# A change to a kernel

A Trainium2 kernel in Tile for eight cores. Each change is traced through the code before it is run; then its result is given, and at the end why.

## The inputs

From the reference program:

~~~python
kernel_name = 'mk_perceiver_d1_seqx_r2_ba9054'
~~~

The reference program's inputs, by name, type and shape, before any split over the cores:

~~~text
x: bfloat16 [64, 32, 512]
ctx_1024: bfloat16 [64, 257, 512]
mask_Bx1x1xS2_fk0: bfloat16 [64, 1, 1, 257]
L0_xattn_Wq: bfloat16 [512, 512]
L0_xattn_bq: bfloat16 [512]
L0_xattn_Wk: bfloat16 [512, 512]
L0_xattn_bk: bfloat16 [512]
L0_xattn_Wv: bfloat16 [512, 512]
L0_xattn_bv: bfloat16 [512]
L0_xattn_Wo: bfloat16 [512, 512]
L0_xattn_bo: bfloat16 [512]
L0_attn_in_proj_w: bfloat16 [512, 2048]
L0_attn_conv_w: bfloat16 [1024, 1, 4]
L0_attn_conv_b: bfloat16 [1024]
L0_attn_x_proj_w: bfloat16 [1024, 33]
L0_attn_dt_w: bfloat16 [1024]
L0_attn_dt_b: bfloat16 [1024]
L0_attn_A_log: bfloat16 [1024, 16]
L0_attn_D: bfloat16 [1024]
L0_attn_out_proj_w: bfloat16 [1024, 512]
L0_ffn_w1: bfloat16 [2048, 512]
L0_ffn_b1: bfloat16 [2048]
L0_ffn_w2: bfloat16 [512, 2048]
L0_ffn_b2: bfloat16 [512]
~~~

## The kernel

This version passes the check below.

~~~python
import ml_dtypes
import numpy as np
import concourse.bass as bass
import concourse.tile as tile
from concourse import mybir
AF = mybir.ActivationFunctionType
OP = mybir.AluOpType
AX = mybir.AxisListType
BF = mybir.dt.bfloat16
F32 = mybir.dt.float32
PSUM = bass.MemoryType.PSUM
DRAM = bass.MemoryType.DRAM
R = 8
NB = 8
T = 32
D = 512
KEYS = 257
G = 4
E = 1024
N = 16
FT = 16
MAGIC = 12582912.0
EPS_LN = 1e-5
EPS_Q = 1e-8
ALL = ("core_a", "core_b", "hbm")
def input_shard_spec():
    return {
        "x": (ALL, None, None),
        "ctx_1024": (ALL, None, None),
        "mask_Bx1x1xS2_fk0": (ALL, None, None, None),
        "L0_ffn_w1": (ALL, None),
        "L0_ffn_w2": (ALL, None),
    }
def _tables():
    p = np.arange(128)
    t_of, b_of = p // 8, p % 8
    qb = p // 16
    ident = np.eye(128)
    bmask = (b_of[:, None] == qb[None, :]).astype(np.float32)
    tsel = (t_of[:, None] == np.arange(16)[None, :]).astype(np.float32)
    tselx = np.repeat(tsel, 128, axis=1)
    cpos = np.zeros((128, 16, 16, 8))
    for t in range(16):
        cpos[:, t, t, :] = (qb[:, None] == np.arange(8)[None, :])
    a = np.concatenate([ident, bmask, tsel], axis=1)
    b = np.concatenate([tselx, cpos.reshape(128, 2048)], axis=1)
    return a.astype(ml_dtypes.bfloat16), b.astype(ml_dtypes.bfloat16)
def kernel(tc, ins, outs):
    nc = tc.nc
    PE, V, S, P, SY = nc.tensor, nc.vector, nc.scalar, nc.gpsimd, nc.sync
    out = outs[0]
    tab_a_np, tab_b_np = _tables()
    tab_a = nc.inline_tensor(tab_a_np, name="tab_a")
    tab_b = nc.inline_tensor(tab_b_np, name="tab_b")
    groups = [list(range(R))]
    cst = tc.tile_pool(name="cst", bufs=1)
    dr = tc.tile_pool(name="dr", bufs=1, space=DRAM)
    with cst as c, dr as dp:
        ta = c.tile([128, 272], BF, name="ta")
        ident, bmask, tsel = ta[:, 0:128], ta[:, 128:256], ta[:, 256:272]
        identf = c.tile([128, 128], F32, name="identf")
        onesf = c.tile([128, 128], F32, name="onesf")
        onesb = c.tile([1, 128], BF, name="onesb")
        x_sb = c.tile([128, 2, D], BF, name="x_sb")
        x2 = c.tile([128, 2, D], F32, name="x2")
        x3 = c.tile([128, 2, D], F32, name="x3")
        eps_t = c.tile([128, 2], F32, name="eps_t")
        wg = c.tile([128, R, 2048], BF, name="wg")
        wsg = c.tile([128, R, 66], F32, name="wsg")
        wsmine = c.tile([128, 66], F32, name="wsmine")
        mxs = c.tile([128, 8], F32, name="mxs")
        mxg = c.tile([128, R, 1], F32, name="mxg")
        mxg2 = c.tile([128, R, 1], F32, name="mxg2")
        res = c.tile([128, 2, D], BF, name="res")
        resg0 = c.tile([128, R, D], BF, name="resg0")
        resg1 = c.tile([128, R, D], BF, name="resg1")
        win = c.tile([128, 4, 2 * E], BF, name="win")
        wout = c.tile([128, 8, D], BF, name="wout")
        wxp = c.tile([128, 8, 33], BF, name="wxp")
        cw = c.tile([128, 8, 4], BF, name="cw")
        cwf = c.tile([128, 8, 4], F32, name="cwf")
        cb = c.tile([8, 128], BF, name="cb")
        cbT = c.tile([128, 8], F32, name="cbT")
        cdiag = c.tile([128, 8, 4, 128], BF, name="cdiag")
        dtw = c.tile([128, E], BF, name="dtw")
        dtb = c.tile([128, E], BF, name="dtb")
        Dbc = c.tile([128, E], BF, name="Dbc")
        Abc = c.tile([128, E], BF, name="Abc")
        al = c.tile([128, 8, N], BF, name="al")
        V.memset(onesf[:], 1.0)
        V.memset(onesb[:], 1.0)
        V.memset(eps_t[:, 0:1], EPS_LN)
        V.memset(eps_t[:, 1:2], -0.5)
        SY.dma_start(out=ta[:], in_=tab_a[:, :])
        SY.dma_start(out=x_sb[:], in_=ins["x"][:, :, :].rearrange("b (a t) d -> t b a d", a=2))
        with tc.collective(
            replica_groups=groups,
            shared_outs=[wg[:], wsg[:], mxg[:], mxg2[:], resg0[:], resg1[:]],
            sems=5,
        ) as cc:
            sem_w, sem_m1, sem_m2, sem_r0, sem_r1 = cc.sems
            def layernorm(pool, src, stats, dst, ai):
                V.bn_stats(stats[:, 0:6], src)
                V.bn_aggr(stats[:, 6:8], stats[:, 0:6])
                P.tensor_tensor(stats[:, 7:8], stats[:, 7:8], eps_t[:, 0:1], OP.add)
                P.tensor_tensor(stats[:, 7:8], stats[:, 7:8], eps_t[:, 1:2], OP.pow)
                V.tensor_scalar(dst, src, stats[:, 6:7], stats[:, 7:8], OP.subtract, OP.mult)
            with (
                tc.tile_pool(name="att", bufs=1) as at,
                tc.tile_pool(name="attw", bufs=2) as aw,
                tc.tile_pool(name="attc", bufs=4) as ac,
                tc.tile_pool(name="atr", bufs=2, space=PSUM) as p_tr,
                tc.tile_pool(name="amm", bufs=2, space=PSUM) as p_mm,
                tc.tile_pool(name="as", bufs=3, space=PSUM) as p_s,
                tc.tile_pool(name="apv", bufs=1, space=PSUM) as p_pv,
            ):
                ctxl = at.tile([8, D], BF, name="ctxl")
                wmine = at.tile([128, 2048], BF, name="wmine")
                KTl = at.tile([128, G, NB], BF, name="KTl")
                ctxTl = at.tile([128, 4, NB], BF, name="ctxTl")
                wq = at.tile([128, 4, D], BF, name="wq", tag="e4")
                wk = at.tile([128, 4, D], BF, name="wk")
                wv = at.tile([128, 4, D], BF, name="wv")
                wo = at.tile([128, 4, D], BF, name="wo")
                bo = at.tile([1, D], BF, name="bo")
                bqkv = at.tile([12, 128], BF, name="bqkv")
                bT = at.tile([128, 12], F32, name="bT")
                Vl = at.tile([8, D], BF, name="Vl")
                Vlms = [at.tile([4, 2, G, 128], BF, name=f"Vlm{i}") for i in range(2)]
                mk = at.tile([128, NB, KEYS], BF, name="mk")
                xn = at.tile([128, 2, D], BF, name="xn", tag="e2")
                xnT = at.tile([128, 4, 256], BF, name="xnT")
                Qb = at.tile([128, NB, G, 4, T], BF, name="Qb")
                OT = at.tile([128, G, 256], BF, name="OT")
                ws = at.tile([128, 12], F32, name="ws")
                dg = at.tile([64, 64], F32, name="dg")
                w_in = lambda k: ins[k][:, :].rearrange("(k p) m -> p k m", p=128)
                c_in = ins["ctx_1024"]
                ctx = {}
                def load_ctx(b):
                    ctx[b] = ac.tile([128, 2, D], BF, name="ctx")
                    (SY if b % 2 else S).dma_start(
                        out=ctx[b][:], in_=c_in[b, 0:256, :].rearrange("(k p) d -> p k d", p=128))
                load_ctx(0)
                load_ctx(1)
                SY.dma_start(out=wq[:], in_=w_in("L0_xattn_Wq"))
                S.dma_start(out=wk[:], in_=w_in("L0_xattn_Wk"))
                SY.dma_start(out=ctxl[:], in_=c_in[:, 256, :])
                S.dma_start(out=wv[:], in_=w_in("L0_xattn_Wv"))
                load_ctx(2)
                load_ctx(3)
                for i, nm in enumerate(("bq", "bk", "bv")):
                    SY.dma_start(out=bqkv[4 * i:4 * i + 4, :],
                                 in_=ins["L0_xattn_" + nm][:].rearrange("(g p) -> g p", p=128))
                SY.dma_start(out=mk[:], in_=ins["mask_Bx1x1xS2_fk0"][:, 0, 0, :].partition_broadcast(128))
                SY.dma_start(out=wo[:], in_=w_in("L0_xattn_Wo"))
                SY.dma_start(out=bo[:], in_=ins["L0_xattn_bo"][None, :])
                SY.dma_start(out=win[:], in_=ins["L0_attn_in_proj_w"][:, :].rearrange("(k p) m -> p k m", p=128))
                S.dma_start(out=wout[:], in_=ins["L0_attn_out_proj_w"][:, :].rearrange("(k p) m -> p k m", p=128))
                SY.dma_start(out=wxp[:], in_=ins["L0_attn_x_proj_w"][:, :].rearrange("(k p) m -> p k m", p=128))
                SY.dma_start(out=cw[:], in_=ins["L0_attn_conv_w"][:, 0, :].rearrange("(k p) m -> p k m", p=128))
                SY.dma_start(out=cb[:], in_=ins["L0_attn_conv_b"][:].rearrange("(k p) -> k p", p=128))
                SY.dma_start(out=al[:], in_=ins["L0_attn_A_log"][:, :].rearrange("(k p) m -> p k m", p=128))
                S.dma_start(out=dtw[:], in_=ins["L0_attn_dt_w"][:].partition_broadcast(128))
                S.dma_start(out=dtb[:], in_=ins["L0_attn_dt_b"][:].partition_broadcast(128))
                S.dma_start(out=Dbc[:], in_=ins["L0_attn_D"][:].partition_broadcast(128))
                P.memset(Qb[:], 0.0)
                for v_ in Vlms:
                    P.memset(v_[:], 0.0)
                V.tensor_copy(identf[:], ident)
                ptb = p_tr.tile([128, 1024], BF, name="tr")
                PE.transpose(ptb[:, 0:12], bqkv[:], ident[0:12, 0:12])
                V.tensor_copy(bT[:], ptb[:, 0:12])
                st = at.tile([128, 2, 8], F32, name="st")
                for a in range(2):
                    layernorm(at, x_sb[:, a], st[:, a], xn[:, a], a)
                pt = p_tr.tile([128, 1024], BF, name="tr")
                for a in range(2):
                    for k in range(4):
                        PE.transpose(pt[:, k * 256 + a * 128:k * 256 + a * 128 + 128],
                                     xn[:, a, k * 128:(k + 1) * 128], ident)
                V.tensor_copy(xnT[:].rearrange("p k t -> p (k t)"), pt[:])
                V.tensor_scalar(bT[:, 0:4], bT[:, 0:4], float(1.0 / np.sqrt(32.0)), None, OP.mult)
                for g in range(G):
                    pq = p_mm.tile([128, 512], F32, name="mm")
                    for k in range(4):
                        PE.matmul(pq[:, 0:256], wq[:, k, g * 128:(g + 1) * 128], xnT[:, k, :],
                                  start=(k == 0), stop=(k == 3))
                    for h in range(4):
                        s = slice(32 * h, 32 * h + 32)
                        o = Qb[s, :, g, h, :]
                        i = pq[s, 0:256].rearrange("p (t b) -> p b t", b=NB)
                        if h % 2:
                            V.tensor_scalar(o, i, float(1.0 / np.sqrt(32.0)), bT[s, g:g + 1], OP.mult, OP.add)
                        else:
                            S.activation(o, i, AF.Identity, bias=bT[s, g:g + 1], scale=float(1.0 / np.sqrt(32.0)))
                pl = p_tr.tile([128, 1024], BF, name="tr")
                for k in range(4):
                    PE.transpose(pl[:, k * 8:k * 8 + 8], ctxl[:, k * 128:(k + 1) * 128], ident[0:8, 0:8])
                V.tensor_copy(ctxTl[:].rearrange("p k b -> p (k b)"), pl[:, 0:32])
                pk = p_mm.tile([128, 512], F32, name="mm")
                for g in range(G):
                    for k in range(4):
                        PE.matmul(pk[:, g * 8:g * 8 + 8], wk[:, k, g * 128:(g + 1) * 128], ctxTl[:, k, :],
                                  start=(k == 0), stop=(k == 3))
                V.tensor_tensor(KTl[:], pk[:, 0:32].rearrange("p (g b) -> p g b", g=G),
                                bT[:, 4:8].unsqueeze(2).to_broadcast([128, G, NB]), OP.add)
                pv = p_mm.tile([128, 512], F32, name="mm")
                for k in range(4):
                    PE.matmul(pv[0:8, :], ctxTl[:, k, :], wv[:, k, :], start=(k == 0), stop=(k == 3))
                V.tensor_copy(Vl[:], pv[0:8, :])
                w1n = at.tile([128, 2, D], BF, name="w1n", tag="e2")
                w2n = at.tile([64, 2048], BF, name="w2n", tag="e4")
                SY.dma_start(out=w1n[:], in_=ins["L0_ffn_w1"][:, :].rearrange("(j p) d -> p j d", p=128))
                SY.dma_start(out=w2n[:], in_=ins["L0_ffn_w2"][:, :])
                def weights_quant():
                    V.tensor_reduce(ws[:, 0:2], w1n[:], AX.X, OP.max, apply_absolute_value=True)
                    V.tensor_reduce(ws[0:64, 2:3], w2n[:], AX.X, OP.max, apply_absolute_value=True)
                    V.memset(ws[64:128, 2:3], 1.0)
                    V.tensor_scalar(ws[:, 3:6], ws[:, 0:3], EPS_Q, float(1.0 / 127.0), OP.max, OP.mult)
                    V.reciprocal(ws[:, 6:9], ws[:, 3:6])
                    V.tensor_copy(wsmine[:, 0:2], ws[:, 3:5])
                    w1f = at.tile([128, 2, D], F32, name="w1f", tag="wf")
                    w1i = at.tile([128, 2, D], BF, name="w1i", tag="wi")
                    for j in range(2):
                        P.tensor_scalar(w1f[:, j], w1n[:, j], ws[:, 6 + j:7 + j], MAGIC, OP.mult, OP.add)
                    P.tensor_scalar(w1f[:], w1f[:], MAGIC + 127.0, MAGIC - 128.0, OP.min, OP.max)
                    P.tensor_scalar(w1i[:], w1f[:], -MAGIC, 1.0, OP.add, OP.mult)
                    p1 = p_tr.tile([128, 1024], BF, name="tr")
                    for j in range(2):
                        for k in range(4):
                            PE.transpose(p1[:, k * 256 + j * 128:k * 256 + j * 128 + 128],
                                         w1i[:, j, k * 128:(k + 1) * 128], ident)
                    V.tensor_copy(wmine[:, 0:1024], p1[:])
                    w2i = at.tile([64, 2048], BF, name="w2i", tag="wi")
                    for j in range(2):
                        s = slice(1024 * j, 1024 * j + 1024)
                        w2f = at.tile([64, 1024], F32, name="w2f", tag="wf")
                        P.tensor_scalar(w2f[:], w2n[:, s], ws[0:64, 8:9], MAGIC, OP.mult, OP.add)
                        P.tensor_scalar(w2f[:], w2f[:], MAGIC + 127.0, MAGIC - 128.0, OP.min, OP.max)
                        P.tensor_scalar(w2i[:, s], w2f[:], -MAGIC, 1.0, OP.add, OP.mult)
                    p2 = p_tr.tile([128, 1024], BF, name="tr")
                    for f in range(FT):
                        PE.transpose(p2[:, f * 64:(f + 1) * 64], w2i[:, f * 128:(f + 1) * 128], ident[0:64, 0:64])
                    V.tensor_copy(wmine[:, 1024:2048], p2[:])
                    V.tensor_scalar(dg[:], identf[0:64, 0:64], ws[0:64, 5:6], None, OP.mult)
                    p3 = p_mm.tile([128, 512], F32, name="mm")
                    PE.matmul(p3[:, 0:64], onesf[0:64, :], dg[:], start=True, stop=True)
                    V.tensor_copy(wsmine[:, 2:66], p3[:, 0:64])
                    inc = cc.remote_dma_broadcast_einops(wg[:], wmine[:], remote_sem=sem_w, repeat="R p f -> S p R f")
                    inc += cc.remote_dma_broadcast_einops(wsg[:], wsmine[:], remote_sem=sem_w, repeat="R p f -> S p R f")
                    cc.wait_inc(sem_w, inc, acquire=[wg[:], wsg[:]])
                def mamba_params():
                    pt = p_tr.tile([128, 1024], BF, name="tr")
                    PE.transpose(pt[:, 0:8], cb[:], ident[0:8, 0:8])
                    V.tensor_copy(cbT[:], pt[:, 0:8])
                    P.tensor_copy(cwf[:], cw[:])
                    for e in range(8):
                        for k in range(4):
                            P.tensor_scalar(cdiag[:, e, k, :], ident, cwf[:, e, k:k + 1], 1.0, OP.mult, OP.mult)
                    alr = at.tile([128, 8, NB, N], BF, name="alr")
                    P.tensor_copy(alr[:], al[:].unsqueeze(2).to_broadcast([128, 8, NB, N]))
                    pt = p_tr.tile([128, 1024], BF, name="tr")
                    for e in range(8):
                        PE.transpose(pt[:, e * 128:(e + 1) * 128], alr[:, e].rearrange("p b n -> p (b n)"), ident)
                    S.activation(Abc[:], pt[:], AF.Exp)
                def attend(b, KT, VV):
                    mkf = aw.tile([128, KEYS], F32, name="mkf")
                    P.tensor_scalar(mkf[:], mk[:, b, :], -1.0e9, 1.0, OP.mult, OP.mult)
                    pt0 = p_tr.tile([128, 1024], BF, name="tr")
                    ptl = p_tr.tile([128, 1024], BF, name="tr")
                    Pb = aw.tile([128, G, KEYS], BF, name="Pb")
                    sm = aw.tile([128, 12], F32, name="sm")
                    for g in range(G):
                        ps = p_s.tile([128, 512], F32, name="s")
                        PE.matmul(ps[:, 0:KEYS], Qb[:, b, g].rearrange("p h t -> p (h t)"), KT[:, g, b % 2, :],
                                  start=True, stop=True)
                        ns = aw.tile([128, KEYS], F32, name="ns")
                        V.tensor_tensor_reduce(ns[:], ps[:, 0:KEYS], mkf[:], -1.0, 3.0e38, OP.add, OP.min,
                                               sm[:, g:g + 1])
                        S.activation(Pb[:, g, :], ns[:], AF.Exp, bias=sm[:, g:g + 1], scale=-1.0,
                                     accum_out=sm[:, 4 + g:5 + g])
                        V.reciprocal(sm[:, 8 + g:9 + g], sm[:, 4 + g:5 + g])
                        P.tensor_scalar(Pb[:, g, :], Pb[:, g, :], sm[:, 8 + g:9 + g], 1.0, OP.mult, OP.mult)
                        for k in range(2):
                            PE.transpose(pt0[:, (k * G + g) * 128:(k * G + g + 1) * 128],
                                         Pb[:, g, k * 128:(k + 1) * 128], ident)
                    PT = aw.tile([128, 2, G, 128], BF, name="PT")
                    V.tensor_copy(PT[:].rearrange("p k g m -> p (k g m)"), pt0[:])
                    PE.transpose(ptl[0:4, 0:128], Pb[:, :, 256], ident)
                    PTl = aw.tile([4, 128], BF, name="PTl")
                    V.tensor_copy(PTl[:], ptl[0:4, 0:128])
                    po = p_pv.tile([128, G, 128], F32, name="pv")
                    for g in range(G):
                        for k in range(2):
                            PE.matmul(po[:, g, :], VV[:, b % 2, k, g * 128:(g + 1) * 128], PT[:, k, g, :],
                                      start=(k == 0), stop=False)
                        PE.matmul(po[:, g, :], Vlms[b // 2 % 2][:, b % 2, g, :], PTl[:], start=False, stop=True)
                    for h in range(4):
                        s = slice(32 * h, 32 * h + 32)
                        V.tensor_tensor(OT[s].rearrange("p g (t b) -> p g t b", b=NB)[:, :, :, b],
                                        po[s, :, 32 * h:32 * h + 32],
                                        bT[s, 8:12].unsqueeze(2).to_broadcast([32, G, T]), OP.add)
                for bp in range(0, NB, 2):
                    ctxT = aw.tile([128, 4, 2, 256], BF, name="ctxT")
                    KT = aw.tile([128, G, 2, KEYS], BF, name="KT")
                    VV = aw.tile([128, 2, 2, D], BF, name="VV")
                    for b in (bp, bp + 1):
                        if b + 2 < NB and b >= 2:
                            load_ctx(b + 2)
                        pc = p_tr.tile([128, 1024], BF, name="tr")
                        for k in range(4):
                            for j in range(2):
                                PE.transpose(pc[:, k * 256 + j * 128:k * 256 + j * 128 + 128],
                                             ctx[b][:, j, k * 128:(k + 1) * 128], ident)
                        V.tensor_copy(ctxT[:, :, b % 2, :], pc[:].rearrange("p (k t) -> p k t", k=4))
                    for g in range(G):
                        pk = p_mm.tile([128, 512], F32, name="mm")
                        for k in range(4):
                            PE.matmul(pk[:], wk[:, k, g * 128:(g + 1) * 128],
                                      ctxT[:, k, :, :].rearrange("p b t -> p (b t)"),
                                      start=(k == 0), stop=(k == 3))
                        S.activation(KT[:, g, :, 0:256], pk[:].rearrange("p (b t) -> p b t", b=2),
                                     AF.Identity, bias=bT[:, 4 + g:5 + g])
                    P.tensor_copy(KT[:, :, :, 256], KTl[:, :, bp:bp + 2])
                    for g in range(G):
                        SY.dma_start(out=Vlms[bp // 2 % 2][g:g + 1, :, g, :], in_=Vl[bp:bp + 2, g * 128:(g + 1) * 128])
                    for b in (bp, bp + 1):
                        for j in range(2):
                            pv = p_mm.tile([128, 512], F32, name="mm")
                            for k in range(4):
                                PE.matmul(pv[:], ctxT[:, k, b % 2, j * 128:(j + 1) * 128], wv[:, k, :],
                                          start=(k == 0), stop=(k == 3))
                            S.activation(VV[:, b % 2, j, :], pv[:], AF.Copy)
                    for b in (bp, bp + 1):
                        attend(b, KT, VV)
                    if bp == 2:
                        weights_quant()
                    if bp == 4:
                        mamba_params()
                for a in range(2):
                    pp = p_mm.tile([128, 512], F32, name="mm")
                    PE.matmul(pp[:], onesb[:], bo[:], start=True, stop=False)
                    for g in range(G):
                        PE.matmul(pp[:], OT[:, g, a * 128:(a + 1) * 128], wo[:, g, :],
                                  start=False, stop=(g == 3))
                    V.tensor_tensor(x2[:, a], pp[:], x_sb[:, a], OP.add)
            with (
                tc.tile_pool(name="mam", bufs=1) as m,
                tc.tile_pool(name="mdA", bufs=3) as mw,
                tc.tile_pool(name="mg", bufs=2) as mg,
            ):
                tb = m.tile([128, 4096], BF, name="tb")
                xn2 = m.tile([128, 2, D], BF, name="xn2")
                xnT2 = m.tile([128, 4, 256], BF, name="xnT2")
                uT = m.tile([128, 8, 24 + 256], BF, name="uT")
                xcT = m.tile([128, 8, 256], BF, name="xcT")
                zs = m.tile([128, 2, E], BF, name="zs")
                bc_ = m.tile([128, 2, 33], F32, name="bc_")
                Bx = m.tile([128, 2, 128], BF, name="Bx")
                Cx = m.tile([128, 2, 128], BF, name="Cx")
                cbd = m.tile([128, 2, 17], F32, name="cbd")
                CT = m.tile([128, 2, 16], BF, name="CT")
                Wd = m.tile([128, 2, 2048], BF, name="Wd")
                Cp = m.tile([128, 2, 2048], BF, name="Cp")
                dt = m.tile([128, 2, E], BF, name="dt")
                dtp = m.tile([128, 2, E], F32, name="dtp")
                dtx = m.tile([128, 2, E], BF, name="dtx")
                xD = m.tile([128, 2, E], BF, name="xD")
                yy = m.tile([128, 2, E], BF, name="yy")
                yT = m.tile([128, 2, 8, 128], BF, name="yT")
                dtd = [dp.tile([16, NB, E], BF, name=f"dtd{a}") for a in range(2)]
                S.dma_start(out=tb[:], in_=tab_b[:, :])
                with (
                    tc.tile_pool(name="mtr", bufs=2, space=PSUM) as p_tr,
                    tc.tile_pool(name="mmm", bufs=4, space=PSUM) as p_mm,
                ):
                    P.memset(uT[:, :, 0:24], 0.0)
                    st = m.tile([128, 2, 8], F32, name="st")
                    for a in range(2):
                        layernorm(m, x2[:, a], st[:, a], xn2[:, a], a)
                    pt = p_tr.tile([128, 1024], BF, name="tr")
                    for a in range(2):
                        for k in range(4):
                            PE.transpose(pt[:, k * 256 + a * 128:k * 256 + a * 128 + 128],
                                         xn2[:, a, k * 128:(k + 1) * 128], ident)
                    V.tensor_copy(xnT2[:].rearrange("p k t -> p (k t)"), pt[:])
                    for e in range(0, 8, 2):
                        pu = p_mm.tile([128, 512], F32, name="mm")
                        for e2 in range(2):
                            for k in range(4):
                                PE.matmul(pu[:, e2 * 256:(e2 + 1) * 256], win[:, k, (e + e2) * 128:(e + e2 + 1) * 128],
                                          xnT2[:, k, :], start=(k == 0), stop=(k == 3))
                        V.tensor_copy(uT[:, e:e + 2, 24:], pu[:].rearrange("p (e t) -> p e t", e=2))
                    for e in range(8):
                        pc = p_mm.tile([128, 512], F32, name="mm")
                        for k in range(4):
                            PE.matmul(pc[:, 0:256], cdiag[:, e, k, :], uT[:, e, k * 8:k * 8 + 256],
                                      start=(k == 0), stop=(k == 3))
                        S.activation(xcT[:, e, :], pc[:, 0:256], AF.Silu, bias=cbT[:, e:e + 1])
                    for a in range(2):
                        for hf in range(2):
                            pz = p_mm.tile([128, 512], F32, name="mm")
                            for k in range(4):
                                PE.matmul(pz[:], xnT2[:, k, a * 128:(a + 1) * 128],
                                          win[:, k, E + hf * 512:E + (hf + 1) * 512], start=(k == 0), stop=(k == 3))
                            S.activation(zs[:, a, hf * 512:(hf + 1) * 512], pz[:], AF.Silu)
                    for a in range(2):
                        px = p_mm.tile([128, 512], F32, name="mm")
                        for e in range(8):
                            PE.matmul(px[:, 0:33], xcT[:, e, a * 128:(a + 1) * 128], wxp[:, e, :],
                                      start=(e == 0), stop=(e == 7))
                        V.tensor_copy(bc_[:, a, :], px[:, 0:33])
                        V.scalar_tensor_tensor(dtp[:, a], dtw[:], bc_[:, a, 32:33], dtb[:], OP.mult, OP.add)
                        S.activation(dt[:, a], dtp[:, a], AF.Softplus)
                        SY.dma_start(out=dtd[a][:].rearrange("t b d -> (t b) d"), in_=dt[:, a])
                        px = p_tr.tile([128, 1024], BF, name="tr")
                        for e in range(8):
                            PE.transpose(px[:, e * 128:(e + 1) * 128], xcT[:, e, a * 128:(a + 1) * 128], ident)
                        V.tensor_tensor(dtx[:, a], dt[:, a], px[:], OP.mult)
                        V.tensor_tensor(xD[:, a], Dbc[:], px[:], OP.mult)
                        V.tensor_tensor(Bx[:, a].rearrange("p (b n) -> p b n", b=NB),
                                        bmask.rearrange("p (b n) -> p b n", b=NB),
                                        bc_[:, a, 0:16].unsqueeze(1).to_broadcast([128, NB, N]), OP.mult)
                        V.tensor_tensor(Wd[:, a].rearrange("p (t m) -> p t m", t=16),
                                        tb[:, 0:2048].rearrange("p (t m) -> p t m", t=16),
                                        Bx[:, a].unsqueeze(1).to_broadcast([128, 16, 128]), OP.mult)
                        V.tensor_tensor(Cx[:, a].rearrange("p (b n) -> p b n", b=NB),
                                        bmask.rearrange("p (b n) -> p b n", b=NB),
                                        bc_[:, a, 16:32].unsqueeze(1).to_broadcast([128, NB, N]), OP.mult)
                        pct = p_mm.tile([128, 512], F32, name="mm")
                        PE.matmul(pct[:, 0:16], Cx[:, a], tsel, start=True, stop=True)
                        V.tensor_copy(CT[:, a], pct[:, 0:16])
                        P.tensor_tensor(Cp[:, a].rearrange("p (t m) -> p t m", t=16),
                                        tb[:, 2048:4096].rearrange("p (t m) -> p t m", t=16),
                                        CT[:, a].unsqueeze(2).to_broadcast([128, 16, 128]), OP.mult)
                        V.tensor_tensor(cbd[:, a, 0:16], bc_[:, a, 0:16], bc_[:, a, 16:32], OP.mult)
                        V.tensor_reduce(cbd[:, a, 16:17], cbd[:, a, 0:16], AX.X, OP.add)
                        V.scalar_tensor_tensor(xD[:, a], dtx[:, a], cbd[:, a, 16:17], xD[:, a], OP.mult, OP.add)
                with (
                    tc.tile_pool(name="mh", bufs=2, space=PSUM) as p_h,
                    tc.tile_pool(name="my", bufs=1, space=PSUM) as p_y,
                    tc.tile_pool(name="mo", bufs=1, space=PSUM) as p_o,
                ):
                    TC = 2
                    dAs = {}
                    def make_dA(t0):
                        a = t0 // 16
                        db = mw.tile([128, TC, E], BF, name="db")
                        src = dtd[a][t0 % 16:t0 % 16 + TC].rearrange("t b d -> b t d")
                        for b in range(NB):
                            (SY if b % 2 else S).dma_start(
                                out=db[b * 16:(b + 1) * 16], in_=src[b].partition_broadcast(16))
                        da = mw.tile([128, TC, E], BF, name="da")
                        for j in range(TC):
                            eng = P if (t0 + j) % 2 else V
                            eng.tensor_tensor(db[:, j], db[:, j], Abc[:], OP.mult)
                        S.activation(da[:], db[:], AF.Exp, scale=-1.0)
                        for j in range(TC):
                            dAs[t0 + j] = da[:, j]
                    make_dA(0)
                    make_dA(2)
                    g_prev = [None, None]
                    h_prev = [None, None]
                    for a in range(2):
                        py = [p_y.tile([128, 512], F32, name=f"y{hf}") for hf in range(2)]
                        for tl in range(16):
                            t = a * 16 + tl
                            if t % TC == 0 and t + 2 * TC < T:
                                make_dA(t + 2 * TC)
                            for hf in range(2):
                                s = slice(hf * 512, (hf + 1) * 512)
                                if t > 0:
                                    g = mg.tile([128, 512], BF, name=f"g{hf}")
                                    V.tensor_tensor(g[:], h_prev[hf][:], dAs[t][:, s], OP.mult)
                                    g_prev[hf] = g
                                if t < T - 1:
                                    ph = p_h.tile([128, 512], F32, name=f"h{hf}")
                                    PE.matmul(ph[:], Wd[:, a, tl * 128:(tl + 1) * 128], dtx[:, a, s],
                                              start=True, stop=(t == 0))
                                    if t > 0:
                                        PE.matmul(ph[:], ident, g[:], start=False, stop=True)
                                    h_prev[hf] = ph
                                if t > 0:
                                    PE.matmul(py[hf][:], Cp[:, a, tl * 128:(tl + 1) * 128], g[:],
                                              start=(t == 1 or tl == 0), stop=(tl == 15))
                        for hf in range(2):
                            s = slice(hf * 512, (hf + 1) * 512)
                            V.tensor_tensor(yy[:, a, s], py[hf][:], xD[:, a, s], OP.add)
                        V.tensor_tensor(yy[:, a], yy[:, a], zs[:, a], OP.mult)
                        pt = p_o.tile([128, 1024], BF, name="yt")
                        for e in range(8):
                            PE.transpose(pt[:, e * 128:(e + 1) * 128], yy[:, a, e * 128:(e + 1) * 128], ident)
                        S.activation(yT[:, a].rearrange("p e t -> p (e t)"), pt[:], AF.Copy)
                        po = p_o.tile([128, 512], F32, name="po")
                        for e in range(8):
                            PE.matmul(po[:], yT[:, a, e, :], wout[:, e, :], start=(e == 0), stop=(e == 7))
                        V.tensor_tensor_reduce(x3[:, a], po[:], x2[:, a], 1.0, -3.0e38, OP.add, OP.max, mxs[:, a:a + 1])
            with (
                tc.tile_pool(name="ffn", bufs=1) as f_,
                tc.tile_pool(name="ftr", bufs=1, space=PSUM) as p_tr,
                tc.tile_pool(name="fsm", bufs=1, space=PSUM) as p_sm,
                tc.tile_pool(name="fmm", bufs=3, space=PSUM) as p_mm,
            ):
                ln3 = f_.tile([128, 2, D], F32, name="ln3")
                xi = f_.tile([128, 2, D], BF, name="xi")
                xiT = f_.tile([128, 4, 256], BF, name="xiT")
                u = f_.tile([128, FT, 256], F32, name="u")
                hi = f_.tile([128, FT, 256], BF, name="hi")
                b1n = f_.tile([16, 128], BF, name="b1n")
                b1 = f_.tile([128, 4, FT], F32, name="b1")
                b2 = f_.tile([128, D], BF, name="b2")
                b2i = f_.tile([128, D], F32, name="b2i")
                sc2 = f_.tile([128, D], F32, name="sc2")
                x3b = f_.tile([128, 2, D], F32, name="x3b")
                row = f_.tile([1, 8], F32, name="row")
                q = f_.tile([128, 8], F32, name="q")
                hm = f_.tile([128, FT + 2], F32, name="hm")
                SY.dma_start(out=b1n[:], in_=ins["L0_ffn_b1"][:].rearrange("(f p) -> f p", p=128))
                SY.dma_start(out=b2[:], in_=ins["L0_ffn_b2"][:].partition_broadcast(128))
                pb = p_tr.tile([128, 1024], BF, name="tr")
                PE.transpose(pb[:, 0:16], b1n[:], ident[0:16, 0:16])
                V.tensor_copy(b1[:, 0, :], pb[:, 0:16])
                sw1 = wsg[:, :, 0:2]
                st = f_.tile([128, 2, 8], F32, name="st")
                for a in range(2):
                    layernorm(f_, x3[:, a], st[:, a], ln3[:, a], a)
                    V.tensor_scalar(mxs[:, 2 + a:3 + a], mxs[:, a:a + 1], st[:, a, 6:7], st[:, a, 7:8],
                                    OP.subtract, OP.mult)
                V.tensor_tensor(mxs[:, 4:5], mxs[:, 2:3], mxs[:, 3:4], OP.max)
                def global_max(src, gathered, sem, dst):
                    inc = cc.remote_dma_broadcast_einops(gathered[:], src, remote_sem=sem, repeat="R p f -> S p R f")
                    cc.wait_inc(sem, inc, acquire=[gathered[:]])
                    V.tensor_reduce(hm[:, FT:FT + 1], gathered[:, :, 0], AX.X, OP.max)
                    ps = p_sm.tile([128, 128], F32, name="sm")
                    PE.transpose(ps[0:1, :], hm[:, FT:FT + 1], identf[:])
                    V.tensor_reduce(row[:, 0:1], ps[0:1, :], AX.X, OP.max)
                    V.tensor_scalar(row[:, 0:1], row[:, 0:1], EPS_Q, float(1.0 / 255.0), OP.max, OP.mult)
                    V.reciprocal(row[:, 1:2], row[:, 0:1])
                    pr = p_sm.tile([128, 128], F32, name="sm")
                    PE.matmul(pr[:, 0:2], onesf[0:1, :], row[:, 0:2], start=True, stop=True)
                    V.tensor_copy(dst, pr[:, 0:2])
                global_max(mxs[:, 4:5], mxg, sem_m1, q[:, 0:2])
                px = p_tr.tile([128, 1024], BF, name="tr")
                for a in range(2):
                    V.tensor_scalar(ln3[:, a], ln3[:, a], q[:, 1:2], MAGIC, OP.mult, OP.add)
                    V.tensor_scalar(ln3[:, a], ln3[:, a], MAGIC, MAGIC + 255.0, OP.max, OP.min)
                    V.tensor_scalar(xi[:, a], ln3[:, a], -MAGIC, None, OP.add)
                    for k in range(4):
                        PE.transpose(px[:, k * 256 + a * 128:k * 256 + a * 128 + 128],
                                     xi[:, a, k * 128:(k + 1) * 128], ident)
                V.tensor_copy(xiT[:].rearrange("p k t -> p (k t)"), px[:])
                b1f = lambda i: b1[:, i, :].rearrange("p (r j) -> p r j", j=2)
                V.tensor_scalar(b1f(1), sw1, q[:, 0:1], None, OP.mult)
                V.reciprocal(b1[:, 2, :], b1[:, 1, :])
                V.tensor_tensor(b1[:, 1, :], b1[:, 0, :], b1[:, 2, :], OP.mult)
                V.tensor_scalar(b1[:, 1, :], b1[:, 1, :], MAGIC, MAGIC, OP.add, OP.subtract)
                V.tensor_tensor(b1f(3), b1f(1), sw1, OP.mult)
                for r in range(R):
                    pm = p_mm.tile([128, 512], F32, name="mm")
                    for j in range(2):
                        for k in range(4):
                            PE.matmul(pm[:, j * 256:(j + 1) * 256],
                                      wg[:, r, k * 256 + j * 128:k * 256 + j * 128 + 128], xiT[:, k, :],
                                      start=(k == 0), stop=(k == 3))
                    for j in range(2):
                        S.activation(u[:, 2 * r + j, :], pm[:, j * 256:(j + 1) * 256], AF.Relu,
                                     bias=b1[:, 3, 2 * r + j:2 * r + j + 1], scale=wsg[:, r, j:j + 1])
                    V.tensor_reduce(hm[:, 2 * r:2 * r + 2], u[:, 2 * r:2 * r + 2, :], AX.X, OP.max)
                V.tensor_reduce(mxs[:, 5:6], hm[:, 0:FT], AX.X, OP.max)
                V.tensor_tensor(mxs[:, 5:6], mxs[:, 5:6], q[:, 0:1], OP.mult)
                global_max(mxs[:, 5:6], mxg2, sem_m2, q[:, 2:4])
                V.tensor_tensor(q[:, 4:5], q[:, 0:1], q[:, 3:4], OP.mult)
                magic = f_.tile([128, 1], F32, name="magic")
                P.memset(magic[:], MAGIC)
                for i in range(4):
                    s = u[:, 4 * i:4 * i + 4, :]
                    V.tensor_scalar(s, s, q[:, 4:5], MAGIC, OP.mult, OP.add)
                    V.tensor_scalar(hi[:, 4 * i:4 * i + 4, :], s, MAGIC + 255.0, MAGIC, OP.min, OP.subtract)
                sw2 = wsg[:, :, 2:66]
                r8 = lambda ap: ap.rearrange("p (r d) -> p r d", r=R)
                V.tensor_scalar(r8(sc2[:]), sw2, q[:, 2:3], None, OP.mult)
                V.reciprocal(b2i[:], sc2[:])
                V.tensor_tensor(b2i[:], b2i[:], b2[:], OP.mult)
                V.tensor_scalar(b2i[:], b2i[:], MAGIC, MAGIC, OP.add, OP.subtract)
                V.tensor_tensor(b2i[:], b2i[:], sc2[:], OP.mult)
                for a in range(2):
                    P.tensor_tensor(x3b[:, a], x3[:, a], b2i[:], OP.add)
                for a in range(2):
                    pm = p_mm.tile([128, 512], F32, name="mm")
                    for f in range(FT):
                        PE.matmul(pm[:], hi[:, f, a * 128:(a + 1) * 128], wg[:, :, 1024 + f * 64:1024 + (f + 1) * 64],
                                  start=(f == 0), stop=(f == FT - 1))
                    V.tensor_tensor(sc2[:] if False else ln3[:, a], pm[:], sc2[:], OP.mult)
                    V.tensor_tensor(res[:, a], ln3[:, a], x3b[:, a], OP.add)
                    rg, sm_ = (resg0, sem_r0) if a == 0 else (resg1, sem_r1)
                    inc = cc.remote_dma_broadcast_einops(rg[:], res[:, a], remote_sem=sm_, repeat="R p f -> S p R f")
                    cc.wait_inc(sm_, inc, acquire=[rg[:]])
        ov = out[:, :, :].rearrange("(r b) (a t) d -> a t b r d", r=R, a=2)
        for a, rg in ((0, resg0), (1, resg1)):
            for r in range(R):
                (SY if r % 2 else S).dma_start(out=ov[a, :, :, r], in_=rg[:, r])
~~~

## The check

Each version is built for the chip and then run in the instruction-level simulator with its race detector on. The run must end, and the outputs must be finite and agree with the reference within bounds. A version can fail by a data race, a semaphore race, a deadlock, NaN or inf, wrong values, a read of memory that it has not written, or a refusal by the build. The simulator fills memory that was never written with NaN and refuses most reads of bytes that still belong to an earlier tile. Tile gives a tile its slot at its first write; tiles of one tag take their slots in the order in which the code first writes them, while other ready work may be reordered; a deadlock over slots is found when the kernel is built.

## Change 1, to the kernel above

~~~diff
--- before.py
+++ after.py
@@ -109,9 +109,9 @@
                 tc.tile_pool(name="att", bufs=1) as at,
                 tc.tile_pool(name="attw", bufs=2) as aw,
                 tc.tile_pool(name="attc", bufs=4) as ac,
-                tc.tile_pool(name="atr", bufs=2, space=PSUM) as p_tr,
+                tc.tile_pool(name="atr", bufs=3, space=PSUM) as p_tr,
                 tc.tile_pool(name="amm", bufs=2, space=PSUM) as p_mm,
-                tc.tile_pool(name="as", bufs=3, space=PSUM) as p_s,
+                tc.tile_pool(name="as", bufs=2, space=PSUM) as p_s,
                 tc.tile_pool(name="apv", bufs=1, space=PSUM) as p_pv,
             ):
                 ctxl = at.tile([8, D], BF, name="ctxl")
@@ -139,31 +139,32 @@
                 ctx = {}
                 def load_ctx(b):
                     ctx[b] = ac.tile([128, 2, D], BF, name="ctx")
-                    (SY if b % 2 else S).dma_start(
+                    SY.dma_start(
                         out=ctx[b][:], in_=c_in[b, 0:256, :].rearrange("(k p) d -> p k d", p=128))
                 load_ctx(0)
+                SY.dma_start(out=wk[:], in_=w_in("L0_xattn_Wk"))
                 load_ctx(1)
-                SY.dma_start(out=wq[:], in_=w_in("L0_xattn_Wq"))
-                S.dma_start(out=wk[:], in_=w_in("L0_xattn_Wk"))
-                SY.dma_start(out=ctxl[:], in_=c_in[:, 256, :])
-                S.dma_start(out=wv[:], in_=w_in("L0_xattn_Wv"))
-                load_ctx(2)
-                load_ctx(3)
+                SY.dma_start(out=wv[:], in_=w_in("L0_xattn_Wv"))
                 for i, nm in enumerate(("bq", "bk", "bv")):
                     SY.dma_start(out=bqkv[4 * i:4 * i + 4, :],
                                  in_=ins["L0_xattn_" + nm][:].rearrange("(g p) -> g p", p=128))
+                SY.dma_start(out=ctxl[:], in_=c_in[:, 256, :])
+                SY.dma_start(out=wq[:], in_=w_in("L0_xattn_Wq"))
                 SY.dma_start(out=mk[:], in_=ins["mask_Bx1x1xS2_fk0"][:, 0, 0, :].partition_broadcast(128))
-                SY.dma_start(out=wo[:], in_=w_in("L0_xattn_Wo"))
-                SY.dma_start(out=bo[:], in_=ins["L0_xattn_bo"][None, :])
-                SY.dma_start(out=win[:], in_=ins["L0_attn_in_proj_w"][:, :].rearrange("(k p) m -> p k m", p=128))
-                S.dma_start(out=wout[:], in_=ins["L0_attn_out_proj_w"][:, :].rearrange("(k p) m -> p k m", p=128))
-                SY.dma_start(out=wxp[:], in_=ins["L0_attn_x_proj_w"][:, :].rearrange("(k p) m -> p k m", p=128))
+                load_ctx(2)
+                load_ctx(3)
                 SY.dma_start(out=cw[:], in_=ins["L0_attn_conv_w"][:, 0, :].rearrange("(k p) m -> p k m", p=128))
                 SY.dma_start(out=cb[:], in_=ins["L0_attn_conv_b"][:].rearrange("(k p) -> k p", p=128))
                 SY.dma_start(out=al[:], in_=ins["L0_attn_A_log"][:, :].rearrange("(k p) m -> p k m", p=128))
-                S.dma_start(out=dtw[:], in_=ins["L0_attn_dt_w"][:].partition_broadcast(128))
-                S.dma_start(out=dtb[:], in_=ins["L0_attn_dt_b"][:].partition_broadcast(128))
-                S.dma_start(out=Dbc[:], in_=ins["L0_attn_D"][:].partition_broadcast(128))
+                SY.dma_start(out=wo[:], in_=w_in("L0_xattn_Wo"))
+                SY.dma_start(out=bo[:], in_=ins["L0_xattn_bo"][None, :])
+                def late_loads():
+                    SY.dma_start(out=win[:], in_=ins["L0_attn_in_proj_w"][:, :].rearrange("(k p) m -> p k m", p=128))
+                    SY.dma_start(out=wxp[:], in_=ins["L0_attn_x_proj_w"][:, :].rearrange("(k p) m -> p k m", p=128))
+                    SY.dma_start(out=dtw[:], in_=ins["L0_attn_dt_w"][:].partition_broadcast(128))
+                    SY.dma_start(out=dtb[:], in_=ins["L0_attn_dt_b"][:].partition_broadcast(128))
+                    SY.dma_start(out=Dbc[:], in_=ins["L0_attn_D"][:].partition_broadcast(128))
+                    SY.dma_start(out=wout[:], in_=ins["L0_attn_out_proj_w"][:, :].rearrange("(k p) m -> p k m", p=128))
                 P.memset(Qb[:], 0.0)
                 for v_ in Vlms:
                     P.memset(v_[:], 0.0)
@@ -220,29 +221,27 @@
                     V.tensor_scalar(ws[:, 3:6], ws[:, 0:3], EPS_Q, float(1.0 / 127.0), OP.max, OP.mult)
                     V.reciprocal(ws[:, 6:9], ws[:, 3:6])
                     V.tensor_copy(wsmine[:, 0:2], ws[:, 3:5])
-                    w1f = at.tile([128, 2, D], F32, name="w1f", tag="wf")
                     w1i = at.tile([128, 2, D], BF, name="w1i", tag="wi")
                     for j in range(2):
-                        P.tensor_scalar(w1f[:, j], w1n[:, j], ws[:, 6 + j:7 + j], MAGIC, OP.mult, OP.add)
-                    P.tensor_scalar(w1f[:], w1f[:], MAGIC + 127.0, MAGIC - 128.0, OP.min, OP.max)
-                    P.tensor_scalar(w1i[:], w1f[:], -MAGIC, 1.0, OP.add, OP.mult)
+                        w1f = at.tile([128, D], F32, name="w1f", tag=f"wf2{j}")
+                        P.tensor_scalar(w1f[:], w1n[:, j], ws[:, 6 + j:7 + j], MAGIC, OP.mult, OP.add)
+                        P.tensor_scalar(w1i[:, j], w1f[:], -MAGIC, 1.0, OP.add, OP.mult)
                     p1 = p_tr.tile([128, 1024], BF, name="tr")
                     for j in range(2):
                         for k in range(4):
                             PE.transpose(p1[:, k * 256 + j * 128:k * 256 + j * 128 + 128],
                                          w1i[:, j, k * 128:(k + 1) * 128], ident)
-                    V.tensor_copy(wmine[:, 0:1024], p1[:])
+                    V.tensor_scalar(wmine[:, 0:1024], p1[:], 127.0, -128.0, OP.min, OP.max)
                     w2i = at.tile([64, 2048], BF, name="w2i", tag="wi")
-                    for j in range(2):
-                        s = slice(1024 * j, 1024 * j + 1024)
-                        w2f = at.tile([64, 1024], F32, name="w2f", tag="wf")
+                    for j in range(4):
+                        s = slice(512 * j, 512 * j + 512)
+                        w2f = at.tile([64, 512], F32, name="w2f", tag=f"wf2{j % 2}")
                         P.tensor_scalar(w2f[:], w2n[:, s], ws[0:64, 8:9], MAGIC, OP.mult, OP.add)
-                        P.tensor_scalar(w2f[:], w2f[:], MAGIC + 127.0, MAGIC - 128.0, OP.min, OP.max)
                         P.tensor_scalar(w2i[:, s], w2f[:], -MAGIC, 1.0, OP.add, OP.mult)
                     p2 = p_tr.tile([128, 1024], BF, name="tr")
                     for f in range(FT):
                         PE.transpose(p2[:, f * 64:(f + 1) * 64], w2i[:, f * 128:(f + 1) * 128], ident[0:64, 0:64])
-                    V.tensor_copy(wmine[:, 1024:2048], p2[:])
+                    V.tensor_scalar(wmine[:, 1024:2048], p2[:], 127.0, -128.0, OP.min, OP.max)
                     V.tensor_scalar(dg[:], identf[0:64, 0:64], ws[0:64, 5:6], None, OP.mult)
                     p3 = p_mm.tile([128, 512], F32, name="mm")
                     PE.matmul(p3[:, 0:64], onesf[0:64, :], dg[:], start=True, stop=True)
@@ -334,10 +333,12 @@
                             S.activation(VV[:, b % 2, j, :], pv[:], AF.Copy)
                     for b in (bp, bp + 1):
                         attend(b, KT, VV)
+                    if bp == 0:
+                        late_loads()
                     if bp == 2:
-                        weights_quant()
-                    if bp == 4:
-                        mamba_params()
+                        with tc.high_priority(-1500):
+                            weights_quant()
+                            mamba_params()
                 for a in range(2):
                     pp = p_mm.tile([128, 512], F32, name="mm")
                     PE.matmul(pp[:], onesb[:], bo[:], start=True, stop=False)
~~~

### Trace

1. Hunks in order.
   - PSUM pools of the attention phase: `atr` 2 to 3, `as` 3 to 2.
   - Loads: every attention load goes to SY and is reordered. Six loads (`win`, `wxp`, `dtw`, `dtb`, `Dbc`, `wout`) move into `late_loads()`.
   - `weights_quant`: `w1f` becomes two [128, 512] F32 tiles with tags `wf20`, `wf21`. `w2f` becomes four [64, 512] F32 tiles on the same two tags. The clamp moves from the fp32 tile to the PSUM evacuation into `wmine`.
   - Main loop: `late_loads()` is called after bp = 0. `weights_quant()` and `mamba_params()` both follow bp = 2 under `tc.high_priority(-1500)`.

2. PSUM space. A "tr" tile is 1024 × 2 B = 2 KiB, one bank. "mm", "s" and "pv" are each 512 × 4 B, one bank. The sum is 3 + 2 + 2 + 1 = 8 banks, the Trainium skill's count per partition. The later phases open their pools after this `with` closes. The space fits exactly.

3. Can two "s" slots stall `attend`? Each g writes `ps` with one matmul, and one `V.tensor_tensor_reduce` reads it. For g = 2 the slot of g = 0 is needed, and its only reader needs `mkf` and `ns`, not any later `ps`. This costs overlap only.

4. "tr" order in `attend`. `pt0` is first written at g = 0. `ptl` is first written by `PE.transpose(ptl[0:4, 0:128], Pb[:, :, 256], ident)`, after all four g. At most `pt0` and `ptl` of one b plus one more are live. Three slots are looser than the two before, and each holder ends with a V copy that waits on no later tile of the tag.

5. Loads before their readers.
   - `bqkv` is loaded before `PE.transpose(ptb[:, 0:12], bqkv[:], ...)`.
   - `ctxl`, `wq`, `wk`, `wv` and `mk` are all issued in the text before their first readers.
   - `cw`, `cb` and `al` keep their place ahead of `mamba_params`; `wo` and `bo` come before the projection.
   - The six late tensors are read only in the mamba phase: `win` in the `pu` and `pz` matmuls, `wxp` in `px`, `dtw`/`dtb` in `dtp`, `Dbc` in `xD`, `wout` in `po`. `late_loads()` runs at bp = 0, so each is written in program order first.

   Their tiles live in `cst`, where no other tile shares their slots. Tile derives the semaphore from each RAW pair, so the change of queue orders nothing wrongly.

6. Could the single SY queue block itself? The DMAs of the attention phase that wait on compute are `w1n` (tag e2, after the transposes of `xn`), `w2n` (tag e4, after the Q matmuls on `wq`), the Vlms rows, and `load_ctx(4..7)`.
   - `w2n` needs `wq`, whose load stands earlier in the text.
   - `w1n` needs `xn`, which comes from `x_sb`, loaded at the top.
   - `load_ctx(4)` at b = 2 needs the slot of `ctx[0]`, whose readers are the bp = 0 transposes. Those need `ctx[0]` and `ident` only.
   - The "ctx" first writes are 0, 1, 2, 3, then 4 and 5 at bp = 2, then 6 and 7 at bp = 4, in four slots.

   No wait points to a load standing behind it.

7. The `wf2` tags with bufs=1. `w1f` j = 0 takes `wf20` and j = 1 takes `wf21`. `w2f` j = 0 takes `wf20` after `P.tensor_scalar(w1i[:, 0], w1f[:], ...)`, j = 1 takes `wf21`, j = 2 takes `wf20` after the `w2i` write of j = 0, and j = 3 takes `wf21`. Each tile has one writer and one reader, both on P. Size: 2 × 2048 B against one 4096 B before, so no growth.

8. The "wi" tag. `w2i` is first written after `w1i` is released, which needs the eight transposes into `p1`. `p1` needs a "tr" slot from bp = 2's attends, all earlier in the text. `w2f` j = 0 may be written earlier and hold `wf20`, but nothing of `w1i` needs that slot again, since the w1f tile on `wf20` precedes it in tag order. No cycle.

9. Values with the clamp moved. The scale is max(|w|, 1e-8)/127, so |w·(1/scale)| is at most 127 plus a few ulp. Adding `MAGIC` in fp32 rounds to an integer in [-127, 127], and `w1f` and `w2f` are F32. After `-MAGIC`, integers of that size are exact in bf16, and transposing is exact. `V.tensor_scalar(wmine[:, 0:1024], p1[:], 127.0, -128.0, OP.min, OP.max)` is then an identity. It has one PSUM tensor input, bf16 at an aligned address, and writes SBUF; the Trainium skill allows VectorE such reads. The full [128, 1024] is written: p1 has 4 × 2 × 128 columns and p2 16 × 64.

10. Partitions for w2: `ws[0:64, 8:9]` comes from `ws[0:64, 2:3]` through the reciprocal of columns 6:9. Column 2 of partitions 64 to 127 is memset to 1.0. Slices 512j to 512j + 512 for j = 0..3 cover all 2048 columns of `w2i`.

11. `mamba_params` at bp = 2 rather than 4. It writes `cbT`, `cwf`, `cdiag` and `Abc` in `cst`, each read only in mamba; `alr` has its own tag. Its inputs `cb`, `cw`, `al` and `ident` are loaded already. Nothing in bp = 4 changes them.

12. Does lowered priority make a slot cycle? The "tr" order after bp = 2 is p1, p2, two `pt`, then `pc` of b = 4. On "mm", `p3` stands before bp = 4's `pk`. So bp = 4's PE work waits for the low-priority block.
    - That block needs `w1n`, `w2n`, `wmine`, P and V; none depends on a bp = 4 result.
    - bp = 4's early-ready P work, `mkf` for b = 4 and 5, takes "mkf" slots freed by b = 2 and 3 and can precede the block on P.
    - `P.tensor_copy(KT[:, :, :, 256], ...)` for bp = 4 needs the KT slot of bp = 0. Both finish without the block.
    - When nothing else is ready, the block is what remains, so it is scheduled.

    The outcome is delay, not a cycle.

13. The remote broadcast. Each core sends `wmine` and `wsmine` and then waits on `sem_w`, which is used nowhere else. A late send still precedes that core's wait through the same code, and every core runs the same program. `wg` and `wsg` have no other writer, and their first readers (`sw1`, the FFN matmuls) follow the acquire. `wmine` lies in the "att" pool, and reuse of its bytes by "mam" waits for its release.

14. `tc.high_priority` with a negative argument: its definition is not printed. It is read as a context manager that shifts scheduling order without touching dependencies.

15. Weighing. No certain fault appears. The riskiest new piece is the demoted block standing ahead of bp = 4 in the "tr" and "mm" order; it closes because its inputs are all produced by bp = 2 or earlier. The riskiest moved read is `dtw`/`win` in mamba, closed by `if bp == 0: late_loads()`. Remaining doubt is the priority call, which could end in a build-time deadlock. The forecast is a pass.

Verdict before the run: it passes the check (chance of passing: 77 in 100).

### Result

The version passed the check.

## Why change 1 passed

A near version was refused by the build:

~~~text
ValueError: Not enough space for pool "attc" with 8 kb per partition, max_allocated=0 in MemoryType.SB. There was 5.625 kb per partition left
Pool allocated at kernel.py:129
~~~

From that version to this one:

~~~diff
--- before.py
+++ after.py
@@ -222,9 +222,9 @@
                     V.reciprocal(ws[:, 6:9], ws[:, 3:6])
                     V.tensor_copy(wsmine[:, 0:2], ws[:, 3:5])
-                    w1f = at.tile([128, 2, D], F32, name="w1f")
                     w1i = at.tile([128, 2, D], BF, name="w1i", tag="wi")
                     for j in range(2):
-                        P.tensor_scalar(w1f[:, j], w1n[:, j], ws[:, 6 + j:7 + j], MAGIC, OP.mult, OP.add)
-                        P.tensor_scalar(w1i[:, j], w1f[:, j], -MAGIC, 1.0, OP.add, OP.mult)
+                        w1f = at.tile([128, D], F32, name="w1f", tag=f"wf2{j}")
+                        P.tensor_scalar(w1f[:], w1n[:, j], ws[:, 6 + j:7 + j], MAGIC, OP.mult, OP.add)
+                        P.tensor_scalar(w1i[:, j], w1f[:], -MAGIC, 1.0, OP.add, OP.mult)
                     p1 = p_tr.tile([128, 1024], BF, name="tr")
                     for j in range(2):
~~~

Space in SBUF is where this could most easily have broken, and the lines of `weights_quant` keep it right. By a rule of Tile, tiles of one tag share `bufs` slots sized to the largest; within one pool, a new tag without `offset=` takes new bytes.

In the near version `w1f` had no tag, so it took its own slot: 2 × 512 × 4 = 4096 B per partition. The `w2f` lines, `tag=f"wf2{j % 2}"`, took two more of 512 × 4 = 2048 B. That is 8192 B. The build then stopped at pool "attc", which needs 4 × 2 × 512 × 2 = 8 KiB, with 5.625 KiB left: 2.375 KiB short.

Here `w1f = at.tile([128, D], F32, name="w1f", tag=f"wf2{j}")` reuses those two slots, 2 × 2048 = 4096 B in all. That gives back 4 KiB, so about 9.625 KiB remain for 8 KiB. The kernel before the change used the same 4096 B, through one tag `"wf"`.

The sharing adds no cycle. Each of these tiles is written once and read once by P, before the next tile of its tag, and nothing in between needs that slot. The moved clamp is harmless, since the rounded values lie within 127 by their scale.

On a chip. No chip run of this version is shown, and a pass in the simulator leaves that open.

The trace in hindsight. The forecast was right. Step 7 decided it: "2 × 2048 B against one 4096 B before, so no growth" recounts correctly, though no SBUF total was formed.

Step 13 is false in "then waits on `sem_w`". Here `cc.wait_inc` declares the count and holds no engine; later accesses to `wg` and `wsg` wait. Its conclusion stands.

Step 12 is incomplete in "That block needs `w1n`, `w2n`, `wmine`, P and V". The block writes `wmine` itself, and it also needs `cb`, `cw`, `al`, PE and S. None of these comes from bp = 4.

Step 6 is false in "Those need `ctx[0]` and `ident` only". The transposes write `pc`, which also needs a "tr" slot from an earlier tile of that tag. The loads behind those tiles (`bqkv`, `x_sb`, `ctxl`) all stand before `load_ctx(4)`, so its conclusion stands.

Step 10 names the wrong columns in "the reciprocal of columns 6:9": the reciprocal is taken of columns 3:6 and written to 6:9. Step 11 is false for `cwf` in "each read only in mamba": `mamba_params` itself reads it to build `cdiag`. Neither slip changes a conclusion.

Step 14 rested on a guess about `tc.high_priority(-1500)`. The pass settles that the build takes it without a deadlock here.

To carry over. When a scratch tile is split or retagged in a nearly full SBUF pool, add up every tag's slot and check that the old and new users still share bytes. Then, for a tag with bufs=1, check that each tile's last read comes before the next tile of its tag.
